# Transformer block: attention, top-two routing, expert layers and weighted combine

A Trainium2 kernel in raw Bass, and a series of changes to it. Each change is traced through the code, then its result is given.

The kernel runs in phases: `setup` prepares biases and small projections, `attention` works through the batches, `route` picks two experts per token and scatters the rows to `xs`, `experts` runs a three-layer network over `TILES_MAX` tiles, and `combine` gathers the two results and adds them to `x1`. Across the phases the tensor engine fills PSUM banks, the scalar and vector engines read them out, gpsimd does elementwise work and indirect transfers, and the sync engine issues plain DMAs. Weights and activations of the experts are split into two fp16 parts, so that one product becomes three matmuls. Each engine has its own instruction stream, and the order between streams comes from counting semaphores: an instruction adds to one with `then_inc`, and a reader or the next writer of the buffer holds at `wait_ge`.

## The inputs

The reference program's inputs, by name, type and shape:

~~~text
x: float32 [8, 512, 256]
cond_256: float32 [8, 64]
L0_cond_Wqkv: float32 [768, 256]
L0_cond_bqkv: float32 [768]
L0_cond_Wout: float32 [256, 256]
L0_cond_bout: float32 [256]
L0_cond_Wc1: float32 [256, 320]
L0_cond_bc1: float32 [256]
L0_cond_Wc2: float32 [16, 256]
L0_cond_bc2: float32 [16]
L0_cond_We1: float32 [256, 64]
L0_cond_be1: float32 [256]
L0_cond_We2: float32 [256, 256]
L0_cond_be2: float32 [256]
L0_cond_ln_g: float32 [256]
L0_cond_ln_b: float32 [256]
L1_cond_rms_w: float32 [256]
L1_cond_wg_W: float32 [256, 8]
L1_cond_wg_b: float32 [8]
L1_cond_gg_W: float32 [64, 8]
L1_cond_gg_b: float32 [8]
L1_cond_W1: float32 [8, 256, 512]
L1_cond_b1: float32 [8, 512]
L1_cond_W2: float32 [8, 512, 512]
L1_cond_b2: float32 [8, 512]
L1_cond_W3: float32 [8, 512, 256]
L1_cond_b3: float32 [8, 256]
~~~

## The kernel

This version passes the check below. Parts that the changes do not touch are left out, as marked.

~~~python
from contextlib import ExitStack
import numpy as np
import concourse.bass as bass
from concourse import mybir
P = 128
B, S, E = 8, 512, 256
H, HD = 16, 16
CD = 64
NX, M = 8, 512
T = B * S
ET = E // P
TT = S // P
G = 4
NG = H // G
HW = 32
SHIFT = HD
COUPLING = 0.3 * 0.7
KEEP = 1.0 - COUPLING
SCALE = 1.0 / float(HD) ** 0.5
RING = 3
TS = 256
TILES_MAX = 2 * T // TS + NX
WSCALE = 16.0
# ... lines 24 to 27 left out
ALU = mybir.AluOpType
ACT = mybir.ActivationFunctionType
X = mybir.AxisListType.X
INPUTS = {
# ... lines 32 to 41 left out
KEPT_ON_CHIP = ("rms_w", "gate_b", "b1", "b2", "b3", "ident", "tri", "count")
def program(nc, dram, out, dbg=None):
    with ExitStack() as ctx:
        def sb(name, shape, dt=F32):
            return ctx.enter_context(nc.sbuf_tensor(name, shape, dt))
        banks = [ctx.enter_context(nc.psum_tensor(f"bank{i}", [P, 512], F32)) for i in range(8)]
# ... lines 48 to 51 left out
        xs = nc.dram_tensor("xs", [(TILES_MAX + 2) * TS, E], F32).ap()
        ys = nc.dram_tensor("ys", [TILES_MAX * TS, E], F32).ap()
        with ExitStack() as own:
            for n, shape in INPUTS.items():
                if n not in KEPT_ON_CHIP + ("xT", "x", "w1", "w2", "w3"):
                    w[n] = own.enter_context(nc.sbuf_tensor("w_" + n, shape, F32))
            fa = own.enter_context(nc.sbuf_tensor("fa", [P, TT, B], F32))
            cbias = own.enter_context(nc.sbuf_tensor("cbias", [P, ET, B], F32))
# ... lines 60 to 68 left out
def setup(nc, dram, banks, w, x1, fa, cbias, gbias, wgr):
    with ExitStack() as own:
        def sb(name, shape, dt=F32):
            return own.enter_context(nc.sbuf_tensor(name, shape, dt))
        loaded = own.enter_context(nc.semaphore("loaded"))
        x_loaded = own.enter_context(nc.semaphore("x_loaded"))
        pe_done = own.enter_context(nc.semaphore("setup_pe"))
        dve_done = own.enter_context(nc.semaphore("setup_dve"))
        act_done = own.enter_context(nc.semaphore("setup_act"))
# ... lines 78 to 85 left out
        @block.sync
        def _(sp):
            sp.dma_start(x1[:, :, :], dram["x"]).then_inc(x_loaded, 16)
            for n, t in w.items():
                sp.dma_start(t[tuple(slice(None) for _ in t.shape)], dram[n]).then_inc(loaded, 16)
        @block.gpsimd
        def _(pool):
            pool.wait_ge(loaded, 16 * len(w))
            pool.wait_ge(x_loaded, 16)
            nc.gpsimd.tensor_tensor(x1[:, :, :], x1[:, :, :],
                                    w["bo"][:, None, :].to_broadcast([P, T // P, E]), ALU.add)
        @block.tensor
        def _(pe):
            pe.wait_ge(loaded, 16 * len(w))
            for m in range(ET):
                nc.tensor.matmul(banks[0][:, m * B:(m + 1) * B], w["we1"][:, m * P:(m + 1) * P], w["cT"][:, :],
                                 start=(m == 0), stop=True, skip_group_check=True)
                nc.tensor.matmul(banks[2][:, m * B:(m + 1) * B], w["wc1c"][:, m * P:(m + 1) * P], w["cT"][:, :],
                                 start=(m == 0), stop=True, skip_group_check=True).then_inc(pe_done, 1)
            pe.wait_ge(dve_done, 1)
            for b in range(B):
                last = nc.tensor.matmul(banks[3][:, b * NX:(b + 1) * NX], crep[:, b, :], w["gg"][:, :],
                                        start=(b == 0), stop=True, skip_group_check=True)
            last.then_inc(pe_done, 1)
            pe.wait_ge(act_done, 2)
            for k in range(ET):
                last = nc.tensor.matmul(banks[4][0:B, 0:E], e1[:, k, :], w["we2"][:, k, :], start=(k == 0), stop=(k == ET - 1))
            last.then_inc(pe_done, 1)
            pe.wait_ge(dve_done, 18)
            for k in range(ET):
                last = nc.tensor.transpose(banks[5][:, k * B:(k + 1) * B], fp[:, k * P:(k + 1) * P], w["ident"][0:B, 0:B])
            last.then_inc(pe_done, 1)
            pe.wait_ge(dve_done, 19)
            for k in range(ET):
                last = nc.tensor.matmul(banks[6][0:B, :], fpT[:, k, :], w["pe"][:, k, :], start=(k == 0), stop=(k == ET - 1))
            last.then_inc(pe_done, 1)
            pe.wait_ge(dve_done, 22)
            for t in range(TT):
                last = nc.tensor.transpose(banks[7][:, t * B:(t + 1) * B], lg[:, t * P:(t + 1) * P], w["ident"][0:B, 0:B])
            last.then_inc(pe_done, 1)
        @block.scalar
        def _(act):
            act.wait_ge(loaded, 16 * len(w))
            act.wait_ge(pe_done, 2)
            for m in range(ET):
                nc.scalar.activation(e1[:, m, :], banks[0][:, m * B:(m + 1) * B], ACT.Relu,
                                     bias=w["be1"][:, m:m + 1]).then_inc(act_done, 1)
            for m in range(ET):
                nc.scalar.activation(cbias[:, m, :], banks[2][:, m * B:(m + 1) * B], ACT.Identity,
                                     bias=w["bc1"][:, m:m + 1])
            act.wait_ge(dve_done, 11)
            nc.scalar.activation(st[:, 7:8], st[:, 3:4], ACT.Sqrt).then_inc(act_done, 1)
            act.wait_ge(dve_done, 20)
            nc.scalar.activation(lg[:, :], banks[6][0:B, :], ACT.Exp, bias=st[:, 5:6],
                                 accum_out=st[:, 6:7]).then_inc(act_done, 1)
        @block.vector
        def _(dve):
            n = [0]
            def chain(ins):
                n[0] += 1
                ins.then_inc(dve_done, 1)
                dve.wait_ge(dve_done, n[0])
            dve.wait_ge(loaded, 16 * len(w))
            chain(nc.vector.tensor_copy(crep[:, :, :], w["cT"][:, :, None].to_broadcast([CD, B, P])))
            for k in range(ET):
                last = nc.vector.tensor_scalar(wgr[:, k, :], w["wg"][:, k, :], w["rms_w"][:, k:k + 1], None, ALU.mult)
            chain(last)
            dve.wait_ge(pe_done, 3)
            gb = gbias[:, :, :]
            chain(nc.vector.tensor_tensor(gb, banks[3][:, 0:B * NX].rearrange("p (b e) -> p b e", b=B),
                                          w["gate_b"][:, 0:1, :].to_broadcast([P, B, NX]), ALU.add))
            chain(nc.vector.tensor_tensor(gb, gb, w["gate_b"][:, 1:2, :].to_broadcast([P, B, NX]), ALU.add))
            dve.wait_ge(pe_done, 4)
            chain(nc.vector.tensor_tensor(fp[:, :], banks[4][0:B, 0:E], w["be2"][:, :], ALU.add))
            chain(nc.vector.reduce_sum(st[:, 0:1], fp[:, :], axis=X))
            chain(nc.vector.tensor_scalar(st[:, 1:2], st[:, 0:1], 1.0 / E, None, ALU.mult))
            chain(nc.vector.tensor_scalar(fp[:, :], fp[:, :], st[:, 1:2], None, ALU.subtract))
            chain(nc.vector.tensor_tensor(sq[:, :], fp[:, :], fp[:, :], ALU.mult))
            chain(nc.vector.reduce_sum(st[:, 2:3], sq[:, :], axis=X))
            chain(nc.vector.tensor_scalar(st[:, 3:4], st[:, 2:3], 1.0 / E, 1e-5, ALU.mult, ALU.add))
            dve.wait_ge(act_done, 3)
            chain(nc.vector.reciprocal(st[:, 4:5], st[:, 7:8]))
            chain(nc.vector.tensor_tensor(st[:, 6:7], st[:, 4:5], st[:, 4:5], ALU.mult))
            chain(nc.vector.tensor_tensor(st[:, 6:7], st[:, 6:7], st[:, 3:4], ALU.mult))
            chain(nc.vector.tensor_scalar(st[:, 6:7], st[:, 6:7], -0.5, 1.5, ALU.mult, ALU.add))
            chain(nc.vector.tensor_tensor(st[:, 4:5], st[:, 4:5], st[:, 6:7], ALU.mult))
            chain(nc.vector.scalar_tensor_tensor(fp[:, :], fp[:, :], st[:, 4:5], w["ln_g"][:, :],
                                                 ALU.mult, ALU.mult))
            chain(nc.vector.tensor_tensor(fp[:, :], fp[:, :], w["ln_b"][:, :], ALU.add))
            dve.wait_ge(pe_done, 5)
            chain(nc.vector.tensor_copy(fpT[:, :, :], banks[5][:, 0:ET * B].rearrange("p (k b) -> p k b", k=ET)))
            dve.wait_ge(pe_done, 6)
            chain(nc.vector.tensor_reduce(st[:, 5:6], banks[6][0:B, :], X, ALU.max, negate=True))
            dve.wait_ge(act_done, 4)
            chain(nc.vector.reciprocal(st[:, 7:8], st[:, 6:7]))
            chain(nc.vector.tensor_scalar(lg[:, :], lg[:, :], st[:, 7:8], COUPLING, ALU.mult, ALU.mult))
            dve.wait_ge(pe_done, 7)
            chain(nc.vector.tensor_copy(fa[:, :, :], banks[7][:, 0:TT * B].rearrange("p (t b) -> p t b", t=TT)))
PLAN = {
    (0, 0): [("q", 3), ("k", 3)],
# ... lines 186 to 201 left out
LAST_WORK = [("ot", 3), ("at", 0), ("at", 1), ("op", 0), ("op", 1)]
NEXT_WORK = [(c, g) for g in range(NG - 1) for c in "qkv"] + [("mt", 0)]
FIRST, TAIL = NEXT_WORK, LAST_WORK
ON_ACT = ("q", "k", "c1")
ORDER = [task for step in range(NG) for slot in range(TT) for task in PLAN[step, slot]]
LEAD = 6
TILES = NG * TT * G
SLOTS = NG * TT
LINKS = 2 * NG + 3
def kept(kind):
    left_out = {"first": LAST_WORK, "mid": [], "last": NEXT_WORK}[kind]
    return [task for task in ORDER if task not in left_out]
def misc_base(kind, b):
    return len(FIRST) if kind == "first" else len(FIRST) + len(kept("first")) + (b - 1) * len(ORDER)
def misc_use(kind, b, task):
    return misc_base(kind, b) + kept(kind).index(task)
TAIL_BASE = misc_base("last", B - 1) + len(kept("last"))
def lead_block(kind, b, g, jt):
    at = g * TT + jt + LEAD
    if at < SLOTS:
        return b, at
    return None if kind == "last" else (b + 1, at - SLOTS)
def batches(engine, body):
    body("first", 0)
    with engine.Fori(1, B - 1) as b:
        body("mid", b)
    body("last", B - 1)
def attention(nc, banks, dram, w, x1, fa, cbias, xs):
    with ExitStack() as own:
        def sb(name, shape, dt=F32):
            return own.enter_context(nc.sbuf_tensor(name, shape, dt))
        def sem(name):
            return own.enter_context(nc.semaphore(name))
# ... lines 235 to 253 left out
        zeros = sb("zeros", [P, 4 * E])
        cleared = sem("cleared")
        xs_cleared = sem("xs_cleared")
        x_in = sem("x_in")
        a_ready, a_read = sem("a_ready"), sem("a_read")
        b_ready, b_read = sem("b_ready"), sem("b_read")
        slots_free = sem("slots_free")
        out_copied = sem("out_copied")
        misc_ready, misc_read = sem("misc_ready"), sem("misc_read")
        z_ready, ez_ready = sem("z_ready"), sem("ez_ready")
        link = sem("link")
        a_bank, b_bank, pv_bank, misc = banks[0:RING], banks[RING:2 * RING], banks[6], banks[7]
        block = own.enter_context(nc.Block())
        @block.sync
        def _(sp):
            sp.dma_start(xT[:, :, :], dram["xT"][:, :, 0:S]).then_inc(x_in, 16)
            def load_next(kind, b):
                sp.wait_ge(misc_ready, misc_use(kind, b, ("c1", 1)) + 1)
                sp.dma_start(xT[:, :, :], dram["xT"][:, :, bass.ds((b + 1) * S, S)]).then_inc(x_in, 16)
            sp.wait_ge(cleared, 5)
            for t in range((TILES_MAX + 2) * TS // (4 * P)):
                sp.dma_start(xs[t * 4 * P:(t + 1) * 4 * P, :].rearrange("(p r) e -> p (r e)", r=4),
                             zeros[:, :]).then_inc(xs_cleared, 16)
            load_next("first", 0)
            with sp.Fori(1, B - 1) as b:
                load_next("mid", b)
            sp.wait_ge(xs_cleared, 16 * ((TILES_MAX + 2) * TS // (4 * P)))
        @block.gpsimd
        def _(pool):
            nc.gpsimd.memset(ones[:, :], 1.0).then_inc(cleared, 1)
            nc.gpsimd.memset(mx[:, :, :, :, :], 0.0).then_inc(cleared, 1)
            nc.gpsimd.memset(v[:, :, :, :, SHIFT + 1:HW], 0.0).then_inc(cleared, 1)
            nc.gpsimd.memset(v[:, :, :, :, SHIFT:SHIFT + 1], 1.0).then_inc(cleared, 1)
            nc.gpsimd.memset(z[:, :, :], 0.0).then_inc(slots_free, TT)
            nc.gpsimd.memset(zeros[:, :], 0.0).then_inc(cleared, 1)
        @block.tensor
        def _(pe):
            def bank_free(read, b, n):
                if n >= RING:
                    pe.wait_ge(read, b * TILES + n - RING + 1)
                elif not (isinstance(b, int) and b == 0):
                    pe.wait_ge(read, b * TILES)
# ... lines 296 to 303 left out
            def b_block(b, g, jt):
                for h in range(G):
                    n = (g * TT + jt) * G + h
                    bank_free(b_read, b, n)
                    r = slice(HW * h, HW * h + HW)
                    nc.tensor.matmul(b_bank[n % RING][:, :], k[r, g, jt * P:(jt + 1) * P], qs[r, g % 2, :],
                                     start=True, stop=True, tile_position=(HW * h, 0)).then_inc(b_ready, 1)
# ... lines 311 to 365 left out
            def inputs_ready(task, b):
                what, i = task
                if task == ("q", 0):
                    pe.wait_ge(x_in, 16 * (b + 2))
                if what == "mt":
                    step = i * TT * G if i > 0 else TILES
                    pe.wait_ge(a_read, b * TILES + step + TT * G)
                if what == "ot":
                    pe.wait_ge(out_copied, b * NG + (i + 1 if i < NG - 1 else 0))
            pe.wait_ge(cleared, 4)
            pe.wait_ge(x_in, 16)
            for no, task in enumerate(FIRST):
                if task == ("mt", 0):
# ... lines 379 to 383 left out
            for at in range(TT, LEAD):
                a_block(0, at)
            def body(kind, b):
                for g in range(NG):
                    for jt in range(TT):
                        if jt == 0:
                            pe.wait_ge(misc_read, misc_use(kind, b, ("mt", g)) + 1 if g else misc_base(kind, b))
                        b_block(b, g, jt)
                        lead = lead_block(kind, b, g, jt)
                        if lead is not None:
                            a_block(*lead)
                        tasks = [t if t in kept(kind) else None for t in PLAN[g, jt]] + [None] * 2
                        for i, task in enumerate(tasks[:2]):
                            if task is not None:
                                inputs_ready(task, b)
                                product(task, misc_use(kind, b, task))
                            if i == 0 and (g, jt) == (0, 0):
                                if kind != "first":
                                    pv(b - 1, NG - 1, TT - 1)
                            elif i == 0:
                                pv(b, g if jt else g - 1, (jt - 1) % TT)
# ... lines 405 to 409 left out
        @block.scalar
        def _(act):
            def read_misc(task, no, b):
                what, i = task
                act.wait_ge(misc_ready, no + 1)
                if what == "c1":
                    nc.scalar.activation(hT[:, i, :], misc[:, :], ACT.Tanh,
                                         bias=cbias[:, i, bass.ds(b, 1)]).then_inc(misc_read, 1)
                else:
                    nc.scalar.activation((q if what == "q" else k)[:, i, :], misc[:, :], ACT.Identity,
                                         bias=w["b" + what][:, i:i + 1]).then_inc(misc_read, 1)
            for no, task in enumerate(FIRST):
                if task[0] in ON_ACT:
                    read_misc(task, no, 0)
            def body(kind, b):
                for g in range(NG):
                    for jt in range(TT):
                        if (g, jt) == (1, 0):
                            act.wait_ge(z_ready, b + 1)
                            nc.scalar.activation(ez[:, :, :], z[:, :, :], ACT.Exp, scale=-1.0).then_inc(ez_ready, 1)
                        act.wait_ge(slots_free, b * SLOTS + g * TT + jt + 1)
                        for h in range(G):
                            n = (g * TT + jt) * G + h
                            act.wait_ge(b_ready, b * TILES + n + 1)
                            nc.scalar.activation(pr[:, jt, h, :], b_bank[n % RING][:, :], ACT.Exp,
                                                 scale=SCALE).then_inc(b_read, 1)
                        for task in PLAN[g, jt]:
                            if task in kept(kind) and task[0] in ON_ACT:
                                read_misc(task, misc_use(kind, b, task), b)
            batches(act, body)
        @block.vector
        def _(dve):
            def reduce_block(b, at):
                g, it = at // TT, at % TT
                for h in range(G):
                    n = at * G + h
                    dve.wait_ge(a_ready, b * TILES + n + 1)
                    nc.vector.tensor_reduce(mx[:, g % 2, it, h, SHIFT:SHIFT + 1], a_bank[n % RING][:, :], X,
                                            ALU.max).then_inc(a_read, 1)
            def copy_out(step):
                dve.wait_ge(slots_free, (step + 2) * TT)
                nc.vector.tensor_copy(oT[:, :], pv_bank[:, :]).then_inc(out_copied, 1)
# ... lines 452 to 509 left out
            def links_before(kind, b):
                return 0 if kind == "first" else LINKS - 3 + (b - 1) * LINKS
            def body(kind, b):
                n = links_before(kind, b)
                for g in range(NG):
                    for jt in range(TT):
                        lead = lead_block(kind, b, g, jt)
                        if lead is not None:
                            reduce_block(*lead)
                        if (g, jt) == (1, 0):
                            dve.wait_ge(ez_ready, b + 1)
                            nc.vector.tensor_scalar(coh[:, :, :], ez[:, :, :], 1e-8 / KEEP, (1.0 + 1e-8) / KEEP,
                                                    ALU.mult, ALU.add).then_inc(link, 1)
                            n = n + 1
                        tasks = [t if t in kept(kind) else None for t in PLAN[g, jt]] + [None] * 2
                        for i, task in enumerate(tasks[:2]):
                            if task is not None and task[0] not in ON_ACT:
                                n = read_misc(task, misc_use(kind, b, task), b, n)
                            if i == 0 and jt == 0 and not (kind == "first" and g == 0):
                                copy_out(b * NG + g - 1)
            batches(dve, body)
            copy_out(B * NG - 1)
            n = links_before("last", B)
            for i, task in enumerate(TAIL):
                n = read_misc(task, TAIL_BASE + i, B, n)
def route(nc, banks, dram, w, x1, gbias, wgr, split, top, slots, expert, xs):
    NT = T // P
    CHUNK = 2048
# ... lines 538 to 540 left out
    with ExitStack() as own:
        def sb(name, shape, dt=F32):
            return own.enter_context(nc.sbuf_tensor(name, shape, dt))
        def sem(name):
            return own.enter_context(nc.semaphore(name))
        raw = sb("raw", [P, 2, CHUNK])
        x1T = sb("x1T", [P, 2, ET, P])
        junk = sb("junk", [P, E])
        ssq = sb("ssq", [P, NT])
# ... lines 550 to 554 left out
        hot = [sb(f"hot{i}", [P, NT, NX]) for i in range(2)]
        both = sb("both", [P, NT, NX])
        key = sb("key", [P, NT, NX])
        scan = [sb(f"scan{i}", [P, NT, NX]) for i in range(2)]
        tiles = sb("tiles", [P, NX])
        ends = sb("ends", [P, NX])
        itiles = sb("itiles", [P, NX], I32)
        owner = sb("owner", [P, TILES_MAX + 2, NX])
        ones = sb("ones2", [P, P])
        raw_in = [sem(f"raw_in{i}") for i in range(2)]
        hi_done, lo_done = sem("hi_done"), sem("lo_done")
        turned, copied, gated = sem("turned"), sem("copied"), sem("gated")
        squares = sem("squares")
        act_done, pe_done, link = sem("route_act"), sem("route_pe"), sem("route_link")
        ones_set, sorted_, placed, scattered = sem("ones_set"), sem("sorted"), sem("placed"), sem("scattered")
        logits, below, sums = banks[2], banks[3], banks[4]
        block = own.enter_context(nc.Block())
        def column(t, at):
            return t[:, :, :, :].rearrange("p e k n -> p (e k n)")[:, at:at + CHUNK]
        @block.sync
        def _(sp):
            for n, (name, at) in enumerate(chunks):
                if n >= 2:
                    sp.wait_ge(lo_done, n - 1)
                sp.dma_start(raw[:, n % 2, :], column(dram[name], at)).then_inc(raw_in[n % 2], 16)
        @block.tensor
        def _(pe):
            def gates(t):
                pe.wait_ge(copied, t + 1)
                for e in range(ET):
                    last = nc.tensor.matmul(logits[:, t * NX:(t + 1) * NX], x1T[:, t % 2, e, :], wgr[:, e, :],
                                            start=(e == 0), stop=(e == ET - 1), skip_group_check=True)
                last.then_inc(gated, 1)
            for t in range(NT):
                if t >= 2:
                    pe.wait_ge(copied, t - 1)
                for e in range(ET):
                    last = nc.tensor.transpose(banks[t % 2][:, e * P:(e + 1) * P], x1[:, t, e * P:(e + 1) * P],
                                               w["ident"][:, :])
                last.then_inc(turned, 1)
                if t >= 1:
                    gates(t - 1)
            gates(NT - 1)
            pe.wait_ge(ones_set, 1)
            pe.wait_ge(sorted_, 1)
            marks = both[:, :, :].rearrange("p t e -> p (t e)")
            nc.tensor.matmul(below[:, 0:NT * NX], w["tri"][:, :], marks, start=True, stop=True)
            nc.tensor.matmul(sums[:, 0:NT * NX], ones[:, :], marks, start=True, stop=True).then_inc(pe_done, 1)
        @block.scalar
        def _(act):
            with act.Fori(0, NT) as t:
                act.wait_ge(squares, t)
                nc.scalar.activation(junk[:, :], x1[:, bass.ds(t, 1), :].rearrange("p a f -> p (a f)"),
                                     ACT.Square, accum_out=ssq[:, bass.ds(t, 1)]).then_inc(squares, 1)
            act.wait_ge(link, 1)
            nc.scalar.activation(root[:, :], tmp[:, :], ACT.Sqrt).then_inc(act_done, 1)
            act.wait_ge(link, 10)
            nc.scalar.activation(gate[:, :, :], g2[:, :, :], ACT.Exp).then_inc(act_done, 1)
            for n, (name, at) in enumerate(chunks):
                act.wait_ge(raw_in[n % 2], 16 * (n // 2 + 1))
                nc.scalar.activation(column(split[name][0], at), raw[:, n % 2, :], ACT.Copy, scale=WSCALE).then_inc(hi_done, 1)
        @block.vector
        def _(dve):
            n = [0]
            def chain(ins):
                n[0] += 1
                ins.then_inc(link, 1)
                dve.wait_ge(link, n[0])
            def over_experts(a):
                return a[:, :, None].to_broadcast([P, NT, NX])
            def each_expert(a):
                return a[:, None, 0:NX].to_broadcast([P, NT, NX])
            V = nc.vector
            for t in range(NT):
                dve.wait_ge(turned, t + 1)
                if t >= 2:
                    dve.wait_ge(gated, t - 1)
                V.tensor_copy(x1T[:, t % 2, :, :].rearrange("p e n -> p (e n)"), banks[t % 2][:, 0:E]).then_inc(copied, 1)
            dve.wait_ge(squares, NT)
            chain(V.tensor_scalar(tmp[:, :], ssq[:, :], 1.0 / E, 1e-6, ALU.mult, ALU.add))
            dve.wait_ge(act_done, 1)
            chain(V.reciprocal(rstd[:, :], root[:, :]))
            chain(V.tensor_tensor(root[:, :], rstd[:, :], rstd[:, :], ALU.mult))
            chain(V.tensor_tensor(root[:, :], root[:, :], tmp[:, :], ALU.mult))
            chain(V.tensor_scalar(root[:, :], root[:, :], -0.5, 1.5, ALU.mult, ALU.add))
            chain(V.tensor_tensor(rstd[:, :], rstd[:, :], root[:, :], ALU.mult))
            dve.wait_ge(gated, NT)
            chain(V.tensor_tensor(gate[:, :, :], logits[:, 0:NT * NX].rearrange("p (t e) -> p t e", t=NT),
                                  over_experts(rstd), ALU.mult))
# ... lines 644 to 652 left out
            for i in range(2):
                chain(V.tensor_reduce(top[:, i, :], src[:, :, :], X, ALU.max))
                chain(V.tensor_tensor(key[:, :, :], src[:, :, :], over_experts(top[:, i, :]), ALU.is_lt))
                chain(V.scalar_tensor_tensor(key[:, :, :], key[:, :, :], float(NX), each_expert(w["count"]),
                                             ALU.mult, ALU.add))
                chain(V.tensor_reduce(tmp[:, :], key[:, :, :], X, ALU.min))
                chain(V.tensor_tensor(hot[i][:, :, :], each_expert(w["count"]), over_experts(tmp), ALU.is_equal))
                if i == 0:
                    chain(V.scalar_tensor_tensor(g2[:, :, :], hot[0][:, :, :], -2.0, gate[:, :, :], ALU.mult, ALU.add))
# ... lines 662 to 672 left out
            upto = scan[cur]
            chain(V.tensor_scalar(itiles[:, :], upto[:, NT - 1, :], float(TS - 1), None, ALU.add))
            chain(V.tensor_scalar(itiles[:, :], itiles[:, :], TS.bit_length() - 1, None, ALU.arith_shift_right))
            chain(V.tensor_copy(tiles[:, :], itiles[:, :]))
            chain(V.tensor_scalar(tiles[:, :], tiles[:, :], 1.0, None, ALU.max))
# ... lines 678 to 680 left out
            NO = TILES_MAX + 2
# ... lines 682 to 697 left out
            for m, (name, at) in enumerate(chunks):
                dve.wait_ge(hi_done, m + 1)
                V.scalar_tensor_tensor(column(split[name][1], at), raw[:, m % 2, :], WSCALE, column(split[name][0], at),
                                       ALU.mult, ALU.subtract).then_inc(lo_done, 1)
        @block.gpsimd
        def _(pool):
            nc.gpsimd.memset(ones[:, :], 1.0).then_inc(ones_set, 1)
            pool.wait_ge(placed, 2)
            for i in range(2):
                for t in range(NT):
                    pool.indirect_dma_start(out=xs, out_offset=bass.IndirectOffsetOnAxis(ap=slots[:, i, t:t + 1], axis=0),
                                            in_=x1[:, t, :], in_offset=None).then_inc(scattered, 16)
            pool.wait_ge(scattered, 16 * 2 * NT)
def experts(nc, banks, w, split, expert, xs, ys):
    MT = M // P
    SUB = TS // P
    with ExitStack() as own:
        def sb(name, shape, dt=F32):
            return own.enter_context(nc.sbuf_tensor(name, shape, dt))
        def sem(name):
            return own.enter_context(nc.semaphore(name))
        x = sb("x_tile", [P, SUB, E])
        xh, xl = sb("xh", [P, ET, TS], F16), sb("xl", [P, ET, TS], F16)
        hf = [sb(f"hf{i}", [P, MT, TS]) for i in range(2)]
        hh = [sb(f"hh{i}", [P, MT, TS], F16) for i in range(2)]
        hl = [sb(f"hl{i}", [P, MT, TS], F16) for i in range(2)]
        y = sb("y", [P, SUB, E])
        x_in, turned, x_hi, x_lo = sem("xt_in"), sem("xt_turned"), sem("x_hi"), sem("x_lo")
        made = [sem(f"layer{i}") for i in range(3)]
        full = [sem(f"full{i}") for i in range(2)]
        hi = [sem(f"hi{i}") for i in range(2)]
        lo = [sem(f"lo{i}") for i in range(2)]
        y_done, y_out = sem("y_done"), sem("y_out")
        layer = [banks[0:2], banks[2:4]]
        y_bank, t_bank = banks[4], banks[5]
        bias = [w["b1"], w["b2"]]
        block = own.enter_context(nc.Block())
        @block.sync
        def _(sp):
            def load(i):
                sp.dma_start(x[:, :, :], xs[bass.ds(i * TS, TS), :].rearrange("(s p) e -> p s e", p=P)).then_inc(x_in, 16)
            load(0)
            sp.wait_ge(turned, 1)
            load(1)
            with sp.Fori(0, TILES_MAX) as i:
                sp.wait_ge(turned, i + 2)
                sp.dma_start(x[:, :, :], xs[bass.ds((i + 2) * TS, TS), :].rearrange("(s p) e -> p s e", p=P))\
                    .then_inc(x_in, 16)
                sp.wait_ge(y_done, i + 1)
                sp.dma_start(ys[bass.ds(i * TS, TS), :].rearrange("(s p) e -> p s e", p=P), y[:, :, :]).then_inc(y_out, 16)
            sp.wait_ge(y_out, 16 * TILES_MAX)
        @block.tensor
        def _(pe):
            def turn(i):
                pe.wait_ge(x_in, (i + 1) * 16)
                pe.wait_ge(x_lo, i)
                for e in range(ET):
                    for s in range(SUB):
                        last = nc.tensor.transpose(t_bank[:, (e * SUB + s) * P:(e * SUB + s + 1) * P],
                                                   x[:, s, e * P:(e + 1) * P], w["ident"][:, :])
                last.then_inc(turned, 1)
            def weights(name, part, e, k, cols):
                return split[name][part][:, bass.ds(e, 1), k, cols].rearrange("p a n -> p (a n)")
            def hidden(which, i, e):
                name, K = ("w1", ET) if which == 0 else ("w2", MT)
                ah, al = (xh, xl) if which == 0 else (hh[0], hl[0])
                if which == 0:
                    pe.wait_ge(x_lo, i + 1)
                for m in range(MT):
                    pe.wait_ge(full[which], i * MT + m // 2 * 2)
                    out = layer[which][m // 2][:, m % 2 * TS:(m % 2 + 1) * TS]
                    c = slice(m * P, (m + 1) * P)
                    for k in range(K):
                        if which == 1 and m == 0:
                            pe.wait_ge(lo[0], i * MT + k + 1)
                        for a, part in ((ah, 0), (ah, 1), (al, 0)):
                            last = nc.tensor.matmul(out, weights(name, part, e, k, c), a[:, k, :],
                                                    start=(k == 0 and a is ah and part == 0),
                                                    stop=(k == K - 1 and a is al), skip_group_check=True)
                    last.then_inc(made[which], 1)
            def final(i, e):
                pe.wait_ge(y_done, i)
                for s in range(SUB):
                    r = slice(s * P, (s + 1) * P)
                    for k in range(MT):
                        if s == 0:
                            pe.wait_ge(lo[1], i * MT + k + 1)
                        for a, part in ((hh[1], 0), (hh[1], 1), (hl[1], 0)):
                            last = nc.tensor.matmul(y_bank[:, s * E:(s + 1) * E], a[:, k, r],
                                                    weights("w3", part, e, k, slice(0, E)),
                                                    start=(k == 0 and a is hh[1] and part == 0),
                                                    stop=(k == MT - 1 and a is hl[1]), skip_group_check=True)
                last.then_inc(made[2], 1)
            def expert_of(i):
                return pe.value_load(expert[0:1, bass.ds(i, 1)], min_val=0, max_val=NX - 1)
            turn(0)
            hidden(0, 0, expert_of(0))
            turn(1)
            with pe.Fori(0, TILES_MAX) as i:
                e = expert_of(i)
                after = expert_of(i + 1)
                hidden(1, i, e)
                hidden(0, i + 1, after)
                turn(i + 2)
                final(i, e)
        @block.scalar
        def _(act):
            def take_turned(i):
                act.wait_ge(turned, i + 1)
                act.wait_ge(made[0], i * MT)
                nc.scalar.activation(xh[:, :, :].rearrange("p e n -> p (e n)"), t_bank[:, :], ACT.Copy).then_inc(x_hi, 1)
            def take_hidden(which, i):
                e = act.value_load(expert[0:1, bass.ds(i, 1)], min_val=0, max_val=NX - 1)
                for m in range(MT):
                    act.wait_ge(made[which], i * MT + m // 2 * 2 + 2)
                    act.wait_ge(lo[which], i * MT)
                    nc.scalar.activation(hf[which][:, m, :], layer[which][m // 2][:, m % 2 * TS:(m % 2 + 1) * TS],
                                         ACT.Relu, bias=bias[which][:, bass.ds(e, 1), m], scale=1.0 / WSCALE)\
                        .then_inc(full[which], 1)
            take_turned(0)
            take_hidden(0, 0)
            take_turned(1)
            with act.Fori(0, TILES_MAX) as i:
                take_hidden(1, i)
                take_hidden(0, i + 1)
                take_turned(i + 2)
        @block.vector
        def _(dve):
            def take_turned(i):
                dve.wait_ge(x_hi, i + 1)
                nc.vector.tensor_tensor(xl[:, :, :].rearrange("p e n -> p (e n)"), t_bank[:, :],
                                        xh[:, :, :].rearrange("p e n -> p (e n)"), ALU.subtract).then_inc(x_lo, 1)
            def take_hidden(which, i):
                for m in range(MT):
                    dve.wait_ge(full[which], i * MT + m + 1)
                    if m == 0:
                        dve.wait_ge(made[which + 1], i * (MT if which == 0 else 1))
                    nc.vector.tensor_copy(hh[which][:, m, :], hf[which][:, m, :]).then_inc(hi[which], 1)
            def take_final(i):
                e = dve.value_load(expert[0:1, bass.ds(i, 1)], min_val=0, max_val=NX - 1)
                dve.wait_ge(made[2], i + 1)
                dve.wait_ge(y_out, i * 16)
                for s in range(SUB):
                    last = nc.vector.scalar_tensor_tensor(y[:, s, :], y_bank[:, s * E:(s + 1) * E], 1.0 / WSCALE,
                                                          w["b3"][:, bass.ds(e, 1), :].rearrange("p a n -> p (a n)"),
                                                          ALU.mult, ALU.add)
                last.then_inc(y_done, 1)
            take_turned(0)
            take_hidden(0, 0)
            take_turned(1)
            with dve.Fori(0, TILES_MAX) as i:
                take_hidden(1, i)
                take_hidden(0, i + 1)
                take_turned(i + 2)
                take_final(i)
        @block.gpsimd
        def _(pool):
            def take_hidden(which, i):
                for m in range(MT):
                    pool.wait_ge(hi[which], i * MT + m + 1)
                    nc.gpsimd.tensor_tensor(hl[which][:, m, :], hf[which][:, m, :], hh[which][:, m, :],
                                            ALU.subtract).then_inc(lo[which], 1)
            take_hidden(0, 0)
            with pool.Fori(0, TILES_MAX) as i:
                take_hidden(1, i)
                take_hidden(0, i + 1)
def combine(nc, x1, top, slots, ys, out):
    NT, RINGS = T // P, 4
    with ExitStack() as own:
        def sem(name):
            return own.enter_context(nc.semaphore(name))
        g = own.enter_context(nc.sbuf_tensor("g", [P, 2, RINGS, E], F32))
        part = own.enter_context(nc.sbuf_tensor("part", [P, RINGS, E], F32))
        gathered = [sem(f"gathered{i}") for i in range(RINGS)]
        half, added, stored = sem("half"), sem("added"), sem("stored")
        block = own.enter_context(nc.Block())
        @block.gpsimd
        def _(pool):
            for t in range(NT):
                if t >= RINGS:
                    pool.wait_ge(added, t - RINGS + 1)
                for i in range(2):
                    pool.indirect_dma_start(out=g[:, i, t % RINGS, :], out_offset=None, in_=ys,
                                            in_offset=bass.IndirectOffsetOnAxis(ap=slots[:, i, t:t + 1], axis=0))\
                        .then_inc(gathered[t % RINGS], 16)
        @block.vector
        def _(dve):
            for t in range(NT):
                dve.wait_ge(gathered[t % RINGS], 32 * (t // RINGS + 1))
                nc.vector.scalar_tensor_tensor(part[:, t % RINGS, :], g[:, 0, t % RINGS, :], top[:, 0, t:t + 1],
                                               x1[:, t, :], ALU.mult, ALU.add).then_inc(half, 1)
                dve.wait_ge(half, t + 1)
                nc.vector.scalar_tensor_tensor(x1[:, t, :], g[:, 1, t % RINGS, :], top[:, 1, t:t + 1],
                                               part[:, t % RINGS, :], ALU.mult, ALU.add).then_inc(added, 1)
        @block.sync
        def _(sp):
            for c in range(NT // TT):
                sp.wait_ge(added, (c + 1) * TT)
                sp.dma_start(out[:, c * TT:(c + 1) * TT, :], x1[:, c * TT:(c + 1) * TT, :]).then_inc(stored, 16)
            sp.wait_ge(stored, 16 * (NT // TT))
def kernel(**inputs):
    import concourse.bacc as bacc
    from concourse.bass_utils import run_bass_kernel_spmd
    arrays = {n: np.ascontiguousarray(a) for n, a in layout(inputs).items()}
    nc = bacc.Bacc("TRN2", target_bir_lowering=False, num_devices=1)
    dram = {}
    for n, shape in INPUTS.items():
        assert list(arrays[n].shape) == shape, n
        dram[n] = nc.dram_tensor("in_" + n, shape, F32, kind="ExternalInput").ap()
    out = nc.dram_tensor("out", OUT, F32, kind="ExternalOutput").ap()
    program(nc, dram, out)
    result = run_bass_kernel_spmd(nc, [{"in_" + n: arrays[n] for n in INPUTS}], core_ids=[0])
    return finish(result.results[0]["out"])
def layout(i):
    def cols(a):
        return np.asarray(a).reshape(-1, P).T
    def rows(a):
        a = np.asarray(a)
        return a.reshape(-1, P, a.shape[-1]).transpose(1, 0, 2)
    def rep(a, n=P):
        return np.broadcast_to(np.asarray(a), (n, np.asarray(a).shape[-1]))
    def strips(a):
        a = np.asarray(a)
        wide = np.zeros((a.shape[0], H, HW), a.dtype)
        wide[:, :, 0:HD] = a.reshape(a.shape[0], H, HD)
        return wide.reshape(a.shape[0], H * HW)
# ... lines 924 to 953 left out
OUT = [P, T // P, E]
def finish(out):
    return np.asarray(out).transpose(1, 0, 2).reshape(B, S, E)
~~~

## The check

Each version is built for the chip and then run in the instruction-level simulator with its race detector on. The run must end, and the outputs must be finite and agree with the reference within bounds. A version can fail by a data race (a PSUM bank conflict among them), a semaphore race, a deadlock, NaN or inf, wrong values, a read of memory that it has not written, or a refusal by the build. The simulator fills memory that was never written with NaN and refuses most reads of bytes that still belong to an earlier tile.

## Change 1, to the kernel above

~~~diff
--- before.py
+++ after.py
@@ -625,11 +625,10 @@
             def each_expert(a):
                 return a[:, None, 0:NX].to_broadcast([P, NT, NX])
             V = nc.vector
-            for t in range(NT):
-                dve.wait_ge(turned, t + 1)
-                if t >= 2:
-                    dve.wait_ge(gated, t - 1)
-                V.tensor_copy(x1T[:, t % 2, :, :].rearrange("p e n -> p (e n)"), banks[t % 2][:, 0:E]).then_inc(copied, 1)
+            with dve.Fori(0, NT // 2) as j:
+                for i in range(2):
+                    dve.wait_ge(turned, 2 * j + i + 1)
+                    V.tensor_copy(x1T[:, i, :, :].rearrange("p e n -> p (e n)"), banks[i][:, 0:E]).then_inc(copied, 1)
             dve.wait_ge(squares, NT)
             chain(V.tensor_scalar(tmp[:, :], ssq[:, :], 1.0 / E, 1e-6, ALU.mult, ALU.add))
             dve.wait_ge(act_done, 1)
~~~

The vector engine's copies of the transposed tiles into `x1T` become a runtime loop over pairs of tiles, and the wait on `gated` inside it is removed. Two things are to be checked: whether the wait on `turned` alone orders each write of a half of `x1T` after the `gates` matmuls that read that half, and whether `2 * j + i + 1` gives every tile its own count.

`gates(t - 2)` reads `x1T[:, t % 2]`, the half that the copy for tile `t` writes. The tensor engine issues `gates(t - 2)` at the end of trip `t - 1`; trip `t` follows with the transposes, whose last one carries `last.then_inc(turned, 1)`. The Trainium skill, page "TensorE: Matmul & The Clock Gate", says that a transpose is a matmul in transpose mode and that matmuls start and complete in program order. So `turned` reaches `t + 1` only when the matmuls of `gates(t - 2)` have completed, which is the event that `gated` at `t - 1` stood for.

`NT` is 4096 // 128 = 32, so the loop makes 16 trips of two copies. With `t = 2 * j + i` the wait is for `t + 1`: it runs through 1, 2, ..., 32 with no gap and no repeat. `i` equals `t % 2`, so `x1T[:, i, :, :]` and `banks[i]` are the halves that the tensor engine uses for that tile.

`copied` still gets 32 increments, the count that `gates(NT - 1)` needs, and `dve.wait_ge(gated, NT)` still precedes the read of `logits`.

Verdict: it passes the check.

Result: the version passed the check.

## Change 2, to the kernel above

~~~diff
--- before.py
+++ after.py
@@ -221,6 +221,9 @@
     if at < SLOTS:
         return b, at
     return None if kind == "last" else (b + 1, at - SLOTS)
+def after(engine, semaphore, count):
+    if not (isinstance(count, int) and count == 0):
+        engine.wait_ge(semaphore, count)
 def batches(engine, body):
     body("first", 0)
     with engine.Fori(1, B - 1) as b:
@@ -602,10 +605,13 @@
             nc.tensor.matmul(sums[:, 0:NT * NX], ones[:, :], marks, start=True, stop=True).then_inc(pe_done, 1)
         @block.scalar
         def _(act):
-            with act.Fori(0, NT) as t:
-                act.wait_ge(squares, t)
+            def square(t):
+                after(act, squares, t)
                 nc.scalar.activation(junk[:, :], x1[:, bass.ds(t, 1), :].rearrange("p a f -> p (a f)"),
                                      ACT.Square, accum_out=ssq[:, bass.ds(t, 1)]).then_inc(squares, 1)
+            square(0)
+            with act.Fori(1, NT) as t:
+                square(t)
             act.wait_ge(link, 1)
             nc.scalar.activation(root[:, :], tmp[:, :], ACT.Sqrt).then_inc(act_done, 1)
             act.wait_ge(link, 10)
@@ -732,6 +738,10 @@
         y_bank, t_bank = banks[4], banks[5]
         bias = [w["b1"], w["b2"]]
         block = own.enter_context(nc.Block())
+        def turns(engine, body):
+            body(0)
+            with engine.Fori(1, TILES_MAX) as i:
+                body(i)
         @block.sync
         def _(sp):
             def load(i):
@@ -739,18 +749,18 @@
             load(0)
             sp.wait_ge(turned, 1)
             load(1)
-            with sp.Fori(0, TILES_MAX) as i:
+            def body(i):
                 sp.wait_ge(turned, i + 2)
-                sp.dma_start(x[:, :, :], xs[bass.ds((i + 2) * TS, TS), :].rearrange("(s p) e -> p s e", p=P))\
-                    .then_inc(x_in, 16)
+                load(i + 2)
                 sp.wait_ge(y_done, i + 1)
                 sp.dma_start(ys[bass.ds(i * TS, TS), :].rearrange("(s p) e -> p s e", p=P), y[:, :, :]).then_inc(y_out, 16)
+            turns(sp, body)
             sp.wait_ge(y_out, 16 * TILES_MAX)
         @block.tensor
         def _(pe):
             def turn(i):
                 pe.wait_ge(x_in, (i + 1) * 16)
-                pe.wait_ge(x_lo, i)
+                after(pe, x_lo, i)
                 for e in range(ET):
                     for s in range(SUB):
                         last = nc.tensor.transpose(t_bank[:, (e * SUB + s) * P:(e * SUB + s + 1) * P],
@@ -793,34 +803,36 @@
             turn(0)
             hidden(0, 0, expert_of(0))
             turn(1)
-            with pe.Fori(0, TILES_MAX) as i:
+            def body(i):
                 e = expert_of(i)
-                after = expert_of(i + 1)
+                e_next = expert_of(i + 1)
                 hidden(1, i, e)
-                hidden(0, i + 1, after)
+                hidden(0, i + 1, e_next)
                 turn(i + 2)
                 final(i, e)
+            turns(pe, body)
         @block.scalar
         def _(act):
             def take_turned(i):
                 act.wait_ge(turned, i + 1)
-                act.wait_ge(made[0], i * MT)
+                after(act, made[0], i * MT)
                 nc.scalar.activation(xh[:, :, :].rearrange("p e n -> p (e n)"), t_bank[:, :], ACT.Copy).then_inc(x_hi, 1)
             def take_hidden(which, i):
                 e = act.value_load(expert[0:1, bass.ds(i, 1)], min_val=0, max_val=NX - 1)
                 for m in range(MT):
                     act.wait_ge(made[which], i * MT + m // 2 * 2 + 2)
-                    act.wait_ge(lo[which], i * MT)
+                    after(act, lo[which], i * MT)
                     nc.scalar.activation(hf[which][:, m, :], layer[which][m // 2][:, m % 2 * TS:(m % 2 + 1) * TS],
                                          ACT.Relu, bias=bias[which][:, bass.ds(e, 1), m], scale=1.0 / WSCALE)\
                         .then_inc(full[which], 1)
             take_turned(0)
             take_hidden(0, 0)
             take_turned(1)
-            with act.Fori(0, TILES_MAX) as i:
+            def body(i):
                 take_hidden(1, i)
                 take_hidden(0, i + 1)
                 take_turned(i + 2)
+            turns(act, body)
         @block.vector
         def _(dve):
             def take_turned(i):
@@ -831,12 +843,12 @@
                 for m in range(MT):
                     dve.wait_ge(full[which], i * MT + m + 1)
                     if m == 0:
-                        dve.wait_ge(made[which + 1], i * (MT if which == 0 else 1))
+                        after(dve, made[which + 1], i * (MT if which == 0 else 1))
                     nc.vector.tensor_copy(hh[which][:, m, :], hf[which][:, m, :]).then_inc(hi[which], 1)
             def take_final(i):
                 e = dve.value_load(expert[0:1, bass.ds(i, 1)], min_val=0, max_val=NX - 1)
                 dve.wait_ge(made[2], i + 1)
-                dve.wait_ge(y_out, i * 16)
+                after(dve, y_out, i * 16)
                 for s in range(SUB):
                     last = nc.vector.scalar_tensor_tensor(y[:, s, :], y_bank[:, s * E:(s + 1) * E], 1.0 / WSCALE,
                                                           w["b3"][:, bass.ds(e, 1), :].rearrange("p a n -> p (a n)"),
@@ -845,11 +857,12 @@
             take_turned(0)
             take_hidden(0, 0)
             take_turned(1)
-            with dve.Fori(0, TILES_MAX) as i:
+            def body(i):
                 take_hidden(1, i)
                 take_hidden(0, i + 1)
                 take_turned(i + 2)
                 take_final(i)
+            turns(dve, body)
         @block.gpsimd
         def _(pool):
             def take_hidden(which, i):
@@ -858,9 +871,10 @@
                     nc.gpsimd.tensor_tensor(hl[which][:, m, :], hf[which][:, m, :], hh[which][:, m, :],
                                             ALU.subtract).then_inc(lo[which], 1)
             take_hidden(0, 0)
-            with pool.Fori(0, TILES_MAX) as i:
+            def body(i):
                 take_hidden(1, i)
                 take_hidden(0, i + 1)
+            turns(pool, body)
 def combine(nc, x1, top, slots, ys, out):
     NT, RINGS = T // P, 4
     with ExitStack() as own:
~~~

The change takes the first turn of the `squares` loop and of each engine's loop in `experts` out of the runtime loop, and sends several waits through `after`, which drops constant zero counts. Two things are to be checked: whether every engine in `experts` issues its `body` once for each of the `TILES_MAX` turns, and whether each wait that `after` drops guards nothing.

`turns` runs `body(0)` and then `engine.Fori(1, TILES_MAX)`. `TILES_MAX` is 2 * 4096 // 256 + 8 = 40, so that is 1 + 39 turns. It is called as `turns(sp, body)`, `turns(pe, body)`, `turns(act, body)`, `turns(dve, body)` and `turns(pool, body)`, so all five engines run the same 40 turns. In `route`, `square(0)` and the loop from 1 to `NT` give the 32 increments that `dve.wait_ge(squares, NT)` asks for.

`after` drops a wait only for the integer 0, a count that any semaphore already meets. The buffers agree: `square(0)` is the first write of `junk`, and `turn(0)` finds no earlier tile in `t_bank`. `xh`, `hf`, `hh` and `y` each have no reader before their turn-0 write, since the readers that `made`, `lo` and `y_out` count themselves wait for that write.

Inside `body(0)` the next turn has constant but nonzero counts: `take_hidden(0, 1)` waits for `lo[0]` at 4. In the runtime loop `i` is no Python integer, so every wait is emitted.

Verdict: it passes the check.

Result: the version passed the check.

## Change 3, to the kernel above

~~~diff
--- before.py
+++ after.py
@@ -561,7 +561,7 @@
         itiles = sb("itiles", [P, NX], I32)
         owner = sb("owner", [P, TILES_MAX + 2, NX])
         ones = sb("ones2", [P, P])
-        raw_in = [sem(f"raw_in{i}") for i in range(2)]
+        raw_in = sem("raw_in")
         hi_done, lo_done = sem("hi_done"), sem("lo_done")
         turned, copied, gated = sem("turned"), sem("copied"), sem("gated")
         squares = sem("squares")
@@ -576,7 +576,7 @@
             for n, (name, at) in enumerate(chunks):
                 if n >= 2:
                     sp.wait_ge(lo_done, n - 1)
-                sp.dma_start(raw[:, n % 2, :], column(dram[name], at)).then_inc(raw_in[n % 2], 16)
+                sp.dma_start(raw[:, n % 2, :], column(dram[name], at)).then_inc(raw_in, 16)
         @block.tensor
         def _(pe):
             def gates(t):
@@ -611,7 +611,7 @@
             act.wait_ge(link, 10)
             nc.scalar.activation(gate[:, :, :], g2[:, :, :], ACT.Exp).then_inc(act_done, 1)
             for n, (name, at) in enumerate(chunks):
-                act.wait_ge(raw_in[n % 2], 16 * (n // 2 + 1))
+                act.wait_ge(raw_in, 16 * (n + 1))
                 nc.scalar.activation(column(split[name][0], at), raw[:, n % 2, :], ACT.Copy, scale=WSCALE).then_inc(hi_done, 1)
         @block.vector
         def _(dve):
~~~

The two semaphores that counted loads into the two halves of `raw` become one `raw_in`, on which the scalar engine waits for `16 * (n + 1)`. Two things are to be checked: whether each half of `raw` is reloaded only after `lo_done` covers its last readers, and whether `raw_in` at `16 * (n + 1)` means that chunk `n` has landed whole.

The sync engine reloads `raw[:, n % 2, :]` for `n >= 2` after `sp.wait_ge(lo_done, n - 1)`. That count means the vector engine's subtract for chunk `n - 2` is finished, and this subtract itself waited for `hi_done`, the scalar engine's copy of the same chunk. Both readers of the half are done, so the reload is ordered.

Chunks 0 and 1 have no such wait. The sync engine issues both DMAs back to back, and both now add 16 to the one `raw_in`. The Trainium skill, page "DMA: Bandwidth & Descriptors", says that up to 16 DMA engines each post their own +1, that completion is not in issue order, and that two transfers in flight on one semaphore can fill each other's count.

The scalar engine's first wait on `raw_in` is for 16. Fifteen increments from chunk 0 and one from chunk 1 make 16, and so do sixteen from chunk 1 alone. The wait can pass while part of `raw[:, 0, :]` has not landed, and the `ACT.Copy` then reads it. A chip can take this order too.

Verdict: it fails with a semaphore race.

Result: the version failed with a semaphore race.

~~~text
SemaphoreRace: Activation (I-3840) waits for semaphore $119 raw_in >= 16, which can be met by SP (I-3588) (incremented it to 16) and also by SP (I-3589) (incremented it to 32): on hardware the wait may pass after either.
~~~
